# A change to a kernel

A Trainium2 kernel in raw Bass. Each change is traced through the code before it is run; then its result is given, and at the end why.

## The inputs

The reference program's inputs, by name, type and shape:

~~~text
dense_ctx: float32 [2048, 16]
ids: int32 [2048, 40]
tbl_0: float32 [125000, 64]
tbl_1: float32 [1000, 64]
tbl_2: float32 [12500, 64]
tbl_3: float32 [1000, 64]
tbl_4: float32 [125000, 64]
tbl_5: float32 [1250, 64]
tbl_6: float32 [125000, 64]
tbl_7: float32 [1250, 64]
tbl_8: float32 [1000, 64]
tbl_9: float32 [1000, 64]
tbl_10: float32 [1000, 64]
tbl_11: float32 [1000, 64]
tbl_12: float32 [1000, 64]
tbl_13: float32 [1000, 64]
tbl_14: float32 [1000, 64]
tbl_15: float32 [1250, 64]
tbl_16: float32 [1250, 64]
tbl_17: float32 [12500, 64]
tbl_18: float32 [1000, 64]
tbl_19: float32 [1000, 64]
tbl_20: float32 [1250, 64]
tbl_21: float32 [1000, 64]
tbl_22: float32 [1000, 64]
tbl_23: float32 [1250, 64]
tbl_24: float32 [12500, 64]
tbl_25: float32 [12500, 64]
tbl_26: float32 [12500, 64]
tbl_27: float32 [1250, 64]
tbl_28: float32 [1000, 64]
tbl_29: float32 [1000, 64]
tbl_30: float32 [12500, 64]
tbl_31: float32 [1250, 64]
tbl_32: float32 [12500, 64]
tbl_33: float32 [1250, 64]
tbl_34: float32 [1250, 64]
tbl_35: float32 [1250, 64]
tbl_36: float32 [1250, 64]
tbl_37: float32 [1250, 64]
tbl_38: float32 [1250, 64]
tbl_39: float32 [1250, 64]
W_top1: float32 [796, 512]
b_top1: float32 [512]
W_top2: float32 [512, 256]
b_top2: float32 [256]
W_top3: float32 [256, 1]
L0_rec_W: float32 [780, 64, 64]
~~~

## The kernel

This version passes the check below. Parts that the changes do not touch are left out, as marked.

~~~python
import concourse.bass as bass
from concourse import mybir
from contextlib import ExitStack
import itertools
BATCH, FIELDS, DIM = 2048, 40, 64
PAIRS = FIELDS * (FIELDS - 1) // 2
DENSE, H1, H2 = 16, 512, 256
P = 128
CB = 512
CHUNKS = BATCH // CB
SUB = CB // P
T = FIELDS // 2
FT = 4
FF = 2 * FT
KEPT = 6
MORE = range(2 * FT, 2 * KEPT)
FIRST_X = 30
XS = range(FIRST_X, FIRST_X + (T - 2 * FT) // 2)
KIND = (0, 0, 1, 1)
ROW_REST = 4
ROW_RING = 3
REDUCE_LAG = 3
VECTOR_RING = 3
VECTOR_EVERY = 5
VECTOR_SPACE = 10
POOL_RING = 2
POOL_EVERY = (4, 4, 4, 2)
LEVELS = (32, 16, 8, 4, 2, 1)
MADE = (2, 3)
MADE_FIELDS = range(2 * MADE[0], 2 * MADE[1] + 2)
CHOICES, CHOICE_ROWS = 8, 125
TABLE_PARTS = ((0, 112), (112, CHOICE_ROWS))
FIELD_ORDER = [0, 1, 2, 3, 8, 9, 10, 11, 4, 5, 6, 7] + list(range(12, FIELDS))
TILE = 32
TILES = P // TILE
SUMB = 2
PRING = 6
LAG = 4
UBUF = 3
GRING = 3
SLOT = 4
WRING = 7
PIECE_RING = 3
HUBS = (FT, KEPT)
SWAPS = (T, T + 1)
HUB_OF = dict(zip(SWAPS, HUBS))
ROLES = {FT: KEPT, FT + 1: KEPT + 1, KEPT: FT, KEPT + 1: FT + 1, SWAPS[0]: SWAPS[1]}
EARLY = 9
SINGLE = range(4, 10)
EARLY_EVERY = 2
ZTWO = 2
EMB_RING = 12
TSTEPS = T // 2
M1, M2 = H1 // P, H2 // P
TOP_GROUPS = M1 + M2 + 1
TOP_FIRST = 20
TOP_EVERY = 19
TURN_LAG = 8
HOLD = 2
TRANSPOSE_LEAD = 2
LANDING = (11, 17, 18, 18)
FIRST_PART = 44
FIRST_STEPS = 2
CHUNK_STEPS = {1: (115, 3.9), 2: (277, 4.9), 3: (477, 4.9)}
POOL_FROM = 275
def pair(i, j):
    return i * FIELDS - i * (i + 1) // 2 + (j - i - 1)
def pair_of(a, b):
    return pair(*sorted((FIELD_ORDER[a], FIELD_ORDER[b])))
def field(t, half):
    return 2 * HUB_OF[t] + 1 - half if t in HUB_OF else 2 * t + half
def make_columns(kind):
    hub, swap = HUBS[0], SWAPS[0]
    columns = []
    for t in range(hub + 1, T):
        new = [("col", k, t) for k in range(hub + 1, t) if kind == 0 or t < 2 * FT or k not in (KEPT, KEPT + 1)]
        if t % 4 == 3:
            first = len(columns) % 2
            s = t - 3
            own = s == hub
            halves = [("half", s, s + 1, s + 1 if own else hub, hub), ("half", s + 2, s + 3, swap, swap)]
            low = [(s + 2, s + 1), (s + 3, s + 3)] if own else [(s + 1, s), (s + 2, s + 1), (s + 3, s + 3)]
            high = [(s + 1, s + 2), (s + 2, s + 3)] if own else [(s, s), (s + 1, s + 2), (s + 2, s + 3)]
            hubs = [("hub",) + x + y + (hub,) for x, y in zip(low, high)]
            new = new[:first] + halves + hubs + new[first:]
        columns += new
    if kind:
        columns = [x[:1] + tuple(ROLES.get(t, t) for t in x[1:]) for x in columns]
    return columns
def banks_of(step):
    return step[1:3] if step[0] == "half" else (step[5], step[5]) if step[0] == "hub" else (step[2], step[2])
def moving(step, h, e):
    if step[0] == "half":
        return step[1 + h] if h != e else step[3 + h]
    return step[1 + 2 * h + e] if step[0] == "hub" else step[1]
def fields_of(step, h, e):
    return field(moving(step, h, e), h), field(banks_of(step)[h], e)
RUNS = {0: (((6, 0, 5), (4, 5, 6), (6, 6, 8)), ((7, 0, 6), (5, 6, 8))),
        1: (((4, 0, 4), (2, 4, 5), (0, 5, 6), (2, 6, 8)), ((5, 0, 4), (3, 4, 6), (1, 6, 8)))}
AGAINST = {0: range(FF), 1: [f % FT for f in range(FF)]}
for j, x in enumerate(XS):
    a, b = 2 * FT + 2 * j, 2 * FT + 2 * j + 1
    RUNS[x] = tuple(((2 * a + h, 0, len(MORE)), (2 * b + h, len(MORE), FF)) for h in (0, 1))
    AGAINST[x] = [*MORE, *MORE]
ROW_TILES = list(range(FT, T)) + [0, 1]
ALL_ROWS = ROW_TILES + list(XS)
def runs_of(t):
    return RUNS[t] if t in RUNS else tuple(((2 * t + h, 0, FF),) for h in (0, 1))
def row_pairs(t):
    out, seen = [], set()
    for runs in runs_of(t):
        for at, first, last in runs:
            for f in AGAINST.get(t, range(FF))[first:last]:
                new = f != at and (at, f) not in seen and (f, at) not in seen and (t not in RUNS or f < at or f == at + 1)
                seen.add((at, f))
                out.append((at, f) if new else None)
    return out
def tiles_used(step):
    if step[0] == "two":
        return tiles_used(step[1]) + tiles_used(step[2])
    if step[0] == "row":
        return sorted({at // 2 for runs in runs_of(step[1]) for at, _, _ in runs})
    tiles = {*banks_of(step), *(moving(step, h, e) for h in (0, 1) for e in (0, 1))}
    return sorted({HUB_OF.get(t, t) for t in tiles})
def make_row_steps(kind):
    tiles = [1, 0]
    for t in range(FT, T):
        tiles.append(t)
        if kind and t > 2 * FT and t % 2:
            tiles.append(XS[(t - 2 * FT) // 2])
    return [("row", t, s) for t in tiles for s in range(SUB)]
COLUMN_STEPS = [make_columns(kind) for kind in (0, 1)]
ROW_STEPS = [make_row_steps(kind) for kind in (0, 1)]
N_COLUMNS = [len(x) for x in COLUMN_STEPS]
PARTS = 2
def make_whole(kind):
    steps, rows = [], list(ROW_STEPS[kind])
    count = len(rows)
    every = (N_COLUMNS[kind] - ROW_REST) / count
    for m, step in enumerate(COLUMN_STEPS[kind]):
        while rows and m >= (count - len(rows)) * every:
            assert max(tiles_used(rows[0])) <= max(max(tiles_used(x)) for x in COLUMN_STEPS[kind][:m + 1])
            steps.append(rows.pop(0))
        steps.append(step)
    assert not rows
    return steps
# ... lines 147 to 160 left out
def spread(columns, rows):
    every = (len(columns) + 1) / (len(rows) + 1)
    out = []
    for m in range(len(columns) + 1):
        count = len(rows) if m == len(columns) else min(len(rows), int((m + 1) / every))
        out += rows[sum(x[0] == "row" for x in out):count]
        out += columns[m:m + 1]
    return out
FIRST = make_first()
N = len(FIRST)
STEPS = [FIRST] + [make_whole(kind) for kind in KIND[1:]]
assert all(len(x) == N for x in STEPS)
COLUMNS = [[n for n, s in enumerate(steps) if s[0] != "row"] for steps in STEPS]
ROWS = [[n for n, s in enumerate(steps) if s[0] == "row"] for steps in STEPS]
COLUMN_COUNT = [N_COLUMNS[kind] for kind in KIND]
assert [len(x) for x in COLUMNS] == COLUMN_COUNT
COLUMNS_BEFORE = [sum(COLUMN_COUNT[:c]) for c in range(CHUNKS)]
GROUPS = 2
LAST_GROUP = GROUPS - 1
ROW_BLOCK = 2 * GROUPS
ROW_BLOCKS = -(-len(ALL_ROWS) * 2 * FF // P)
ZG = ROW_BLOCK + ROW_BLOCKS
H2_BLOCK = 2
DENSE_AT = len(ROW_TILES) * 2 * FF
def parts(c):
    return range(PARTS) if c == 0 else range(1)
def samples(c, q):
    width = CB // len(parts(c))
    return slice(q * width, (q + 1) * width)
def blocks_of(c, q):
    count = SUB // len(parts(c))
    return range(q * count, (q + 1) * count)
def part_of(c, n):
    return n * len(parts(c)) // N
def stream(c, q):
    return q if c == 0 else PARTS - 1 + c
STREAMS = stream(CHUNKS - 1, 0) + 1
assert all(count % SLOT == 0 for count in N_COLUMNS)
STREAM_KINDS = [KIND[c] for c in range(CHUNKS) for _ in parts(c)]
SLOTS = [(kind, x) for kind in STREAM_KINDS for x in range(N_COLUMNS[kind] // SLOT)]
FIRST_SLOT = [sum(N_COLUMNS[kind] // SLOT for kind in STREAM_KINDS[:x]) for x in range(STREAMS)]
def given_slot(x):
    kind, at = SLOTS[x]
    return kind * N_COLUMNS[0] // SLOT + at
def column_of(c, n):
    return len(parts(c)) * COLUMNS[c].index(n) % COLUMN_COUNT[c]
def slot_of(c, n):
    return FIRST_SLOT[stream(c, part_of(c, n))] + column_of(c, n) // SLOT
def make_pieces():
    out = []
    for c in range(CHUNKS):
        for n in ROWS[c]:
            x = stream(c, part_of(c, n)), STEPS[c][n][1]
            if x not in out:
                out.append(x)
    return out
PIECES = make_pieces()
PIECE = {x: i for i, x in enumerate(PIECES)}
def piece_of(c, n):
    return PIECE[stream(c, part_of(c, n)), STEPS[c][n][1]]
SLOT_DONE = {slot_of(c, n): c * N + n for c in range(CHUNKS) for n in COLUMNS[c]}
PIECE_DONE = {piece_of(c, n): c * N + n for c in range(CHUNKS) for n in ROWS[c]}
def make_loads():
    out = [(SLOT_DONE.get(x - WRING, -1), 2 * x / WRING, "slot", x) for x in range(len(SLOTS))]
    out += [(PIECE_DONE.get(x - PIECE_RING, -1), 2 * x / PIECE_RING - 1, "piece", x) for x in range(len(PIECES))]
    return [x[2:] for x in sorted(out)]
LOADS = make_loads()
Z_FIRST = (0, P // 2)
assert Z_FIRST[1] % (SUMB * PARTS) == 0
def group_at(m):
    return max(g for g in range(GROUPS) if Z_FIRST[g] <= m)
def make_places(kind):
    out, count = [], [0] * GROUPS
    for m in range(N_COLUMNS[kind]):
        g = group_at(m)
        sums = []
        for halves in (((0, 0), (0, 1)), ((1, 0), (1, 1))):
            k = count[g]
            count[g] += 1
            sums += [(h, e, e, k % TILES, k // TILES) for h, e in halves]
        out.append(sums)
    assert max(count) <= P
    return out
PLACES = [make_places(kind) for kind in (0, 1)]
Z_LAST = {}
for kind in (0, 1):
    for m, sums in enumerate(PLACES[kind]):
        for h, e, bank, cg, r in sums:
            Z_LAST[kind, group_at(m), bank, cg] = m, h, e
ROWS_SUMMED = max(TILE * cg + r + 1 for m, sums in enumerate(PLACES[1]) if group_at(m) for _, _, _, cg, r in sums)
FREE_ROWS = P - ROWS_SUMMED
assert 2 * FREE_ROWS >= DENSE
def rows_summed(c, g):
    return ROWS_SUMMED if KIND[c] and g == LAST_GROUP else P
def make_batches():
    out = []
    for c in range(CHUNKS):
        width = len(parts(c))
        batches = []
        for q in parts(c):
            for g in range(GROUPS):
                end = Z_FIRST[g + 1] if g < LAST_GROUP else COLUMN_COUNT[c]
                for m in range(Z_FIRST[g], end, SUMB * width):
                    batches.append((q, g, range(m, min(m + SUMB * width, end))))
        out.append(batches)
    return out
BATCHES = make_batches()
SUMS_BEFORE = [sum(len(BATCHES[x]) for x in range(c)) for c in range(CHUNKS)]
def last_product(c, j):
    q, _, columns = BATCHES[c][j]
    return (q * COLUMN_COUNT[c] + columns[-1]) // len(parts(c))
PRODUCT_SUMMED = {}
# ... lines 273 to 276 left out
Z_GROUPS = {}
for c in range(CHUNKS):
    for j, (q, g, _) in enumerate(BATCHES[c]):
        Z_GROUPS[c, g, q] = j
Z_ORDER = list(Z_GROUPS)
TOPS = [(1, m) for m in range(M1)] + [(2, m) for m in range(M2)] + [(3, 0)]
assert len(TOPS) == TOP_GROUPS
def make_needs():
    needs = {}
    for c in range(CHUNKS):
        for n, s in enumerate(STEPS[c]):
            for t in tiles_used(s):
                needs.setdefault((c, part_of(c, n), t // 2), n)
    return needs
NEEDS = make_needs()
def make_emb_last():
    out = {}
    for c in range(CHUNKS):
        for n, step in enumerate(STEPS[c]):
            for t in tiles_used(step):
                out[c, t // 2] = c * N + n
    return out
EMB_LAST = make_emb_last()
def emb_at(c, t):
    return (c * TSTEPS + t // 2) % EMB_RING * 2 + t % 2
def emb_before(c, i):
    x = c * TSTEPS + i - EMB_RING
    return EMB_LAST[divmod(x, TSTEPS)] if x >= 0 else None
def reduced_in(c, which):
    return sum(x < (c + 1) * N for x in which)
def issue_step(c, q, f, s):
    if c == 0 and q == 0:
        return 0
    f += blocks_of(c, q).index(s) / len(blocks_of(c, q))
    i, j = int(f // 4), f % 4
    here = NEEDS[c, q, i]
    before = NEEDS[c, q, i - 1] if i else here - 4
    in_time = c * N + before + j * (here - before) / 4 - 14
    begin, every = CHUNK_STEPS[c] if c else (FIRST_PART, FIRST_STEPS)
    steady = begin + every * f
    return max(1, int(min(in_time, steady)))
def tiles_at(c, t, q):
    return range(t, t + (1 if (c, q) == (0, 0) and t in SINGLE else 2))
def make_transposes():
    out = []
    for c in range(CHUNKS):
        for q in parts(c):
            new, t = [], 0
            while t < T:
                new.append((c, t, q))
                t += len(tiles_at(c, t, q))
            out += sorted(new, key=lambda x: x != (0, MADE[0], 0))
    return out
TRANSPOSES = make_transposes()
TURN_OF = {(c, x, q): n for n, (c, t, q) in enumerate(TRANSPOSES) for x in tiles_at(c, t, q)}
def turned(c, step, q):
    return max(TURN_OF[c, t, q] for t in tiles_used(step))
def make_transpose_steps():
    out = []
    for c, t, q in TRANSPOSES:
        i = t // 2
        need = c * N + min(n for n, s in enumerate(STEPS[c]) if part_of(c, n) == q and {*tiles_at(c, t, q)} & {*tiles_used(s)})
        if c == 0 and q == 0:
            at = max(need - TRANSPOSE_LEAD, 0)
        else:
            issued = issue_step(c, q, 4 * i + 3, blocks_of(c, q)[-1])
            at = min(need - TRANSPOSE_LEAD, issued + LANDING[c])
            if emb_before(c, i) is not None:
                at = max(at, emb_before(c, i) + 2)
# ... lines 346 to 348 left out
TRANSPOSE_STEPS = make_transpose_steps()
def make_top_steps():
    out = []
    for c in range(1, CHUNKS):
        at = [x for x, *_ in TRANSPOSE_STEPS if c * N + TOP_FIRST <= x < (c + 1) * N - TOP_EVERY][:TOP_GROUPS]
        while len(at) < TOP_GROUPS:
            at.append(at[-1] + TOP_EVERY)
        out += at
    return out
TOP_STEPS = make_top_steps()
def make_reducers():
    rows = [c * N + n for c in range(CHUNKS) for n in ROWS[c]]
    early = [x for x in rows if x < N // PARTS and max(tiles_used(FIRST[x])) <= EARLY]
    on_vector = set(early[EARLY_EVERY - 1::EARLY_EVERY])
    on_vector.update([x for x in rows if x < N and x not in early][VECTOR_EVERY - 1::VECTOR_EVERY])
    for at in TOP_STEPS:
        on_vector.update([x for x in rows if x < at and x // N == at // N][-VECTOR_RING:])
    on_pool = set()
    for c, every in enumerate(POOL_EVERY):
        others = [x for x in rows if x >= POOL_FROM and x // N == c and x not in on_vector]
        on_pool.update(others[every - 1::every])
    return [x for x in rows if x not in on_vector and x not in on_pool], sorted(on_vector), sorted(on_pool)
ON_SCALAR, ON_VECTOR, ON_POOL = make_reducers()
def make_gathers():
    order, rings, counts = [], {}, {}
    filled = {}
    for c in range(CHUNKS):
        for q in parts(c):
            for t in range(T):
                if (c, q) == (0, 0) and t in MADE:
                    continue
                place = ("first", t)
                if t >= KEPT:
                    rings[c, q, t] = len(rings)
                    place = ("ring", rings[c, q, t] % GRING)
                filled[place] = filled.get(place, 0) + 2 * len(blocks_of(c, q))
                counts[c, q, t] = filled[place]
                order.append((c, q, t))
    return order, rings, counts
GATHERS, RING_USE, GATHERED = make_gathers()
RING_ORDER = list(RING_USE)
def make_order():
    out = []
    transposes = list(TRANSPOSE_STEPS)
    sums = [(c, j) for c in range(CHUNKS) for j in range(len(BATCHES[c]))]
    reduces, turns = [], []
    def add_sum():
        at, j = sums.pop(0)
        out.append(("sum", at, j))
        q, g, _ = BATCHES[at][j]
        if Z_GROUPS[at, g, q] == j:
            out.append(("copy z", at, g, q))
    for c in range(CHUNKS):
        for n in range(N):
            while transposes and transposes[0][0] <= c * N + n:
                out.append(("transpose",) + transposes.pop(0)[1:])
                if out[-1][1:] == (0, 0, 0):
                    out.append(("back",))
            if c * N + n in TOP_STEPS:
                out.append(("top", c - 1, TOP_STEPS.index(c * N + n) % TOP_GROUPS))
            out.append(("pairs", c, n))
            if n in ROWS[c]:
                at = c * N + n
                visits = [x for x in TOP_STEPS if at < x <= at + VECTOR_SPACE and x // N == c]
                reduces.append((min(visits) - 1 if at in ON_VECTOR and visits else at + REDUCE_LAG, c, n))
                reduces.sort()
            while reduces and reduces[0][0] <= c * N + n:
                _, at, r = reduces.pop(0)
                out.append(("reduce", at, r))
                if c * N + n >= at * N + ROWS[at][-1] and not any(x[1] == at for x in reduces):
                    turns += [(c * N + n + (x + 1) * TURN_LAG, at, x) for x in (0, 1)]
            while turns and turns[0][0] <= c * N + n:
                out.append(("turn",) + turns.pop(0)[1:])
            while sums and sums[0][0] * N + COLUMNS[sums[0][0]][last_product(*sums[0])] + LAG <= c * N + n:
                add_sum()
    out += [("reduce", at, r) for _, at, r in reduces]
    while sums:
        add_sum()
    if reduces:
        turns += [(0, CHUNKS - 1, x) for x in (0, 1)]
    out += [("turn",) + turn[1:] for turn in turns]
    out += [("top", CHUNKS - 1, group) for group in range(TOP_GROUPS)]
    return out
def make_room(order):
    out, held, ahead = [], [], []
    for i, o in enumerate(order):
        if o[0] == "reduce" and o[1] * N + o[2] in ON_SCALAR:
            steps, j = 0, i + 1
            while j < len(order) and steps < HOLD and order[j][0] not in ("transpose", "top", "turn", "copy z"):
                steps += order[j][0] == "pairs"
                j += 1
            if held or j < len(order) and steps < HOLD and order[j][0] != "turn":
                held.append(o)
                continue
        if o[0] == "turn":
            out += held
            held = []
        out.append(o)
        if o[0] in ("transpose", "top", "copy z") and (i + 1 == len(order) or order[i + 1][0] != "top"):
            out += held
            held = []
    return out + held
ORDER = make_room(make_order())
def make_pool_order():
    out = [(issue_step(c, q, 2 * t + e, s), "gather", c, q, t, e, s)
           for c, q, t in GATHERS for e in (0, 1) for s in blocks_of(c, q)]
    for x in ON_POOL:
        place = max([i for i, o in enumerate(out) if o[0] <= x + 1], default=-1) + 1
        out.insert(place, (x + 1, "reduce", x))
    return [o[1:] for o in out]
POOL_ORDER = make_pool_order()
USES = [o for o in ORDER if o[0] in ("pairs", "transpose", "back", "turn", "top")]
BUFFER = {o: i % UBUF for i, o in enumerate(USES)}
BEFORE = {o: USES[i - UBUF] if i >= UBUF else None for i, o in enumerate(USES)}
Z_COPIES = [o[1:] if o[0] == "copy z" else (o[1], ROW_BLOCK + 2 * o[2], 0) for o in ORDER if o[0] in ("copy z", "turn")]
Z_COPY = {x: i + 1 for i, x in enumerate(Z_COPIES)}
def pair_tower(nc, ids, first_ids, tables, w_pairs, w_rows, dense, dense_rows, w1, b1, w2, b2, w3, y):
    f32 = mybir.dt.float32
    i32, u32 = mybir.dt.int32, mybir.dt.uint32
    ALU = mybir.AluOpType
    ACT = mybir.ActivationFunctionType
    ctx = ExitStack()
    with ctx:
        def sb(name, shape, dt=f32):
            return ctx.enter_context(nc.sbuf_tensor(name, shape, dt))
        def sem(name):
            return ctx.enter_context(nc.semaphore(name))
        weights = sb("weights", [P, WRING, SLOT, P])
        row_weights = sb("row_weights", [P, PIECE_RING, FF * DIM])
        index = sb("index", [P, CHUNKS * SUB * FIELDS], i32)
        first_fields = sb("first_fields", [P, 2, SUB, FF * DIM])
        more_fields = sb("more_fields", [P, 2, SUB, len(MORE) * DIM])
        gathered = sb("gathered", [P, GRING, SUB, P])
        emb = sb("emb", [P, 2 * EMB_RING, CB])
        emb_swap = sb("emb_swap", [P, 2, CB])
        prod = sb("prod", [P, PRING, 2, CB])
        row_prod = sb("row_prod", [P, ROW_RING, 2, FF * DIM])
        row_prod_p = sb("row_prod_p", [P, POOL_RING, 2, FF * DIM])
        row_prod_v = sb("row_prod_v", [P, VECTOR_RING, 2, FF * DIM])
        row_sums = sb("row_sums", [P, 2, SUB, ROW_BLOCKS * P])
        z = sb("z", [P, ZG + ZTWO, CB])
        h1 = sb("h1", [P, M1, CB])
        h2 = z[:, H2_BLOCK:H2_BLOCK + M2, :]
        ysb = h1[:, 0, 0:P]
        w12s = sb("w12s", [P, 2, ZG, P])
        w3s = sb("w3s", [P, M2, TILE])
        b1s = sb("b1s", [P, M1])
        b2s = sb("b2s", [P, M2])
        ident = sb("ident", [P, P])
        numbers = sb("numbers", [P, CHOICES], i32)
        number_floats = sb("number_floats", [P, CHOICES])
        made_tables = h1
        made_ids = z[:, 4:6, :].bitcast(i32)
        id_floats = z[:, 6:8, :]
        band = sb("band", [P, 2 * TILE - 1])
        ones = sb("ones", [1, P])
        u = ctx.enter_context(nc.psum_tensor("u", [P, UBUF, 2, CB], f32))
        zacc = ctx.enter_context(nc.psum_tensor("zacc", [P, 2, CB], f32))
        index_loaded = sem("index_loaded")
        rest_loaded = sem("rest_loaded")
        small_loaded = sem("small_loaded")
        w12_loaded = [sem(f"w12_loaded{i}") for i in (0, 1)]
        dense_loaded = [sem(f"dense_loaded{c}") for c in range(CHUNKS)]
        ids_loaded = sem("ids_loaded")
        tables_loaded = [sem(f"tables_loaded{i}") for i in (0, 1)]
        numbers_made = sem("numbers_made")
        floats_made = sem("floats_made")
        ids_spread = sem("ids_spread")
        choices_made = sem("choices_made")
        choices_read = sem("choices_read")
        rows_back = sem("rows_back")
        fields_made = sem("fields_made")
        ident_made = sem("ident_made")
        band_made = sem("band_made")
# ... lines 523 to 530 left out
        rows_reduced_v = sem("rows_reduced_v")
        rows_reduced_p = sem("rows_reduced_p")
        halved = sem("halved")
        rows_turned = sem("rows_turned")
        u_ready = sem("u_ready")
        prod_ready = sem("prod_ready")
        sums_done = sem("sums_done")
        z_copied = sem("z_copied")
        top_ready = sem("top_ready")
        top_copied = sem("top_copied")
        out_stored = sem("out_stored")
        block = ctx.enter_context(nc.Block())
        def z_blocks(c, q, count=1):
            first = q + (ZG * (c % 2) if q < ZTWO else 0)
            return z[:, first:first + count, :]
        def load_table(engine, i):
            rows = tables[MADE_FIELDS[i]].rearrange("(p k) d -> p (k d)", p=CHOICE_ROWS)
            for first, last in TABLE_PARTS:
                engine.dma_start(made_tables[first:last, i, :], rows[first:last, :]).then_inc(tables_loaded[i // 2], 16)
        def kept(c, s, t):
            fields, at = (first_fields, t) if t < FT else (more_fields, t - FT)
            return fields[:, c % 2, s, at * P:(at + 1) * P]
        @block.sync
        def _(sp):
            first = len(blocks_of(0, 0)) * FIELDS
            sp.dma_start(index[:, 0:first], ids[:, 0:first]).then_inc(index_loaded, 16)
            for i in (0, 1):
                load_table(sp, i)
            for i, (kind, x) in enumerate(LOADS):
                if i == WRING + PIECE_RING:
                    sp.dma_start(index[:, first:], ids[:, first:]).then_inc(rest_loaded, 16)
                if kind == "slot":
                    if x >= WRING:
                        sp.wait_ge(u_ready, SLOT_DONE[x - WRING] + 1)
                    sp.dma_start(weights[:, x % WRING, :, :], w_pairs[given_slot(x), :, :, :]).then_inc(w_loaded[x % WRING], 16)
                else:
                    if x >= PIECE_RING:
                        sp.wait_ge(u_ready, PIECE_DONE[x - PIECE_RING] + 1)
                    sp.dma_start(row_weights[:, x % PIECE_RING, :], w_rows[ALL_ROWS.index(PIECES[x][1]), :, :]
                                 ).then_inc(piece_loaded[x % PIECE_RING], 16)
        @block.gpsimd
        def _(pool):
            pool.memset(ident[:, :], 0.0).then_inc(ident_made, 1)
            pool.wait_ge(ident_made, 1)
            pool.affine_select(out=ident[:, :], in_=ident[:, :], compare_op=ALU.not_equal, fill=1.0, base=0,
                               pattern=[[-1, P]], channel_multiplier=1).then_inc(ident_made, 1)
            pool.iota(numbers[:, :], pattern=[[1, CHOICES]], base=0, channel_multiplier=CHOICES).then_inc(numbers_made, 1)
            pool.wait_ge(index_loaded, 16)
            def gather(c, q, t, e, s):
                first = e == 0 and s == blocks_of(c, q)[0]
                if first and (c, q, t) == (0, 1, 0):
                    pool.wait_ge(rest_loaded, 16)
                if first and t < KEPT:
                    if c >= 2 and t == 0:
                        pool.wait_ge(prod_ready, (c - 2) * N + ROWS[c - 2][-1] + 1)
                    if c >= 2:
                        pool.wait_ge(rows_transposed, TURN_OF[c - 2, t, len(parts(c - 2)) - 1] + 1)
                elif first and RING_USE[c, q, t] >= GRING:
                    at, part, tile = RING_ORDER[RING_USE[c, q, t] - GRING]
                    pool.wait_ge(rows_transposed, TURN_OF[at, tile, part] + 1)
                if issue_step(c, q, 2 * t + e, s):
                    pool.wait_ge(prod_ready, issue_step(c, q, 2 * t + e, s))
                col = (c * SUB + s) * FIELDS + 2 * t + e
                if t < KEPT:
                    to = kept(c, s, t)[:, e * DIM:(e + 1) * DIM]
                    done = first_gathered[t]
                else:
                    to = gathered[:, RING_USE[c, q, t] % GRING, s, e * DIM:(e + 1) * DIM]
                    done = rows_gathered[RING_USE[c, q, t] % GRING]
                pool.indirect_dma_start(
                    out=to, out_offset=None, in_=tables[2 * t + e],
                    in_offset=bass.IndirectOffsetOnAxis(ap=index[:, col:col + 1].bitcast(u32), axis=0),
                ).then_inc(done, 16)
            def reduce_row(at):
                c, n = divmod(at, N)
                r = ON_POOL.index(at)
                pool.wait_ge(prod_ready, at + 1)
                if c >= 2 and at == min(x for x in ON_POOL if x >= c * N):
                    pool.wait_ge(rows_turned, 2 * (c - 1))
                _, t, s = STEPS[c][n]
                q = 2 * ALL_ROWS.index(t) * FF
                x = row_prod_p[:, r % POOL_RING, :, :].rearrange("p h (f d) -> p (h f) d", d=DIM)
                for i, width in enumerate(LEVELS):
                    if i:
                        pool.wait_ge(halved, r * (len(LEVELS) - 1) + i)
                    last = i == len(LEVELS) - 1
                    to = row_sums[:, c % 2, s, q:q + 2 * FF].unsqueeze(2) if last else x[:, :, 0:width]
                    nc.gpsimd.tensor_tensor(to, x[:, :, 0:width], x[:, :, width:2 * width], ALU.add
                                            ).then_inc(rows_reduced_p if last else halved, 1)
            for o in POOL_ORDER:
                if o[0] == "gather":
                    gather(*o[1:])
                else:
                    reduce_row(o[1])
        @block.scalar
        def _(act):
            act.dma_start(made_ids[0:1, :, :], first_ids).then_inc(ids_loaded, 16)
            for i in (2, 3):
                load_table(act, i)
            act.dma_start(w3s[:, :, :], w3).then_inc(small_loaded, 16)
            act.dma_start(b1s[:, :], b1).then_inc(small_loaded, 16)
            act.dma_start(b2s[:, :], b2).then_inc(small_loaded, 16)
            def load_w12(x):
                c, group = divmod(x, TOP_GROUPS - 1)
                if group < M1:
                    act.dma_start(w12s[:, x % 2, :, :], w1[KIND[c], group, :, :, :]).then_inc(w12_loaded[x % 2], 16)
                else:
                    act.dma_start(w12s[:, x % 2, 0:M1, :], w2[group - M1, :, :, :]).then_inc(w12_loaded[x % 2], 16)
            def load_dense(c):
                if not KIND[c]:
                    act.dma_start(row_sums[:, c % 2, :, DENSE_AT:DENSE_AT + DENSE], dense[:, c * SUB:(c + 1) * SUB, :]
                                  ).then_inc(dense_loaded[c], 16)
            load_dense(0)
            load_dense(1)
            def copy_emb(c, t, q, o):
                act.wait_ge(rows_transposed, TURN_OF[c, t, q] + 1)
                i = t // 2
                if emb_before(c, i) is not None:
                    act.wait_ge(prod_ready, emb_before(c, i) + 1)
                at = samples(c, q)
                hub = HUBS[KIND[c]]
                if hub in tiles_at(c, t, q):
                    if c >= 2:
                        act.wait_ge(prod_ready, (c - 1) * N)
                    for h in (0, 1):
                        to, of = slice((1 - h) * DIM, (2 - h) * DIM), slice(h * DIM, (h + 1) * DIM)
                        nc.scalar.activation(emb_swap[to, c % 2, at], u[of, BUFFER[o], hub - t, at], ACT.Copy)
                first, count = emb_at(c, t), len(tiles_at(c, t, q))
                nc.scalar.activation(emb[:, first:first + count, at], u[:, BUFFER[o], 0:count, at], ACT.Copy
                                     ).then_inc(emb_ready, 1)
            def copy_back(o):
                act.wait_ge(rows_back, 1)
                at = blocks_of(0, 0)
                nc.scalar.activation(first_fields[:, 0, at.start:at.stop, MADE[0] * P:(MADE[1] + 1) * P],
                                     u[:, BUFFER[o], 0:len(at), 0:len(MADE) * P], ACT.Copy).then_inc(fields_made, 1)
            def copy_z(c, g, q):
                act.wait_ge(sums_done, SUMS_BEFORE[c] + Z_GROUPS[c, g, q] + 1)
                free_z(c, 2 * g)
                at = samples(c, q)
                rows = rows_summed(c, g)
                nc.scalar.activation(z_blocks(c, 2 * g, 2)[0:rows, :, at], zacc[0:rows, :, at], ACT.Copy).then_inc(z_copied, 1)
            def free_z(c, q):
                if c and q >= ZTWO:
                    act.wait_ge(top_ready, (c - 1) * TOP_GROUPS +
                                (TOP_GROUPS if H2_BLOCK <= q < H2_BLOCK + M2 else M1))
            def copy_turned(c, x, o):
                act.wait_ge(rows_turned, 2 * c + x + 1)
                first = ROW_BLOCK + 2 * x
                free_z(c, first)
                if x == 1 and not KIND[c]:
                    for h in (0, 1):
                        ins = nc.scalar.activation(z[h * DIM:(h + 1) * DIM, first, :], u[0:DIM, BUFFER[o], 0, :], ACT.Copy)
                else:
                    ins = nc.scalar.activation(z[:, first:first + 2 - x, :], u[:, BUFFER[o], 0:2 - x, :], ACT.Copy)
                ins.then_inc(z_copied, 1)
                if x == 1 and c + 2 < CHUNKS:
                    load_dense(c + 2)
            def reduce_rows(c, n):
                act.wait_ge(prod_ready, c * N + n + 1)
                r = ON_SCALAR.index(c * N + n)
                if c >= 2 and c * N + n == min(x for x in ON_SCALAR if x >= c * N):
                    act.wait_ge(rows_turned, 2 * (c - 1))
                _, t, s = STEPS[c][n]
                slot = r % ROW_RING
                for h in (0, 1):
                    for f in range(FF):
                        q = (2 * ALL_ROWS.index(t) + h) * FF + f
                        x = row_prod[:, slot, h, f * DIM:(f + 1) * DIM]
                        last = nc.scalar.activation(x, x, ACT.Copy, accum_out=row_sums[:, c % 2, s, q:q + 1])
                last.then_inc(rows_reduced, 1)
            def copy_top(c, group, o):
# ... lines 702 to 708 left out
                if layer < 3:
                    to, bias = (h1, b1s) if layer == 1 else (h2, b2s)
                    to = to[:, m, :]
                    if layer == 1 and not KIND[c]:
                        to = to.rearrange("p (h s) -> p h s", h=2)
                        acc = u[:, BUFFER[o], :, 0:CB // 2]
                    nc.scalar.activation(to, acc, ACT.Relu, bias=bias[:, m:m + 1]).then_inc(top_copied, 1)
                    next_load = c * (TOP_GROUPS - 1) + group + 2
                    if next_load < CHUNKS * (TOP_GROUPS - 1):
# ... lines 718 to 725 left out
            for o in ORDER:
# ... lines 727 to 733 left out
                elif o[0] == "copy z":
                    copy_z(o[1], o[2], o[3])
                elif o[0] == "reduce" and o[1] * N + o[2] in ON_SCALAR:
                    reduce_rows(o[1], o[2])
                elif o[0] == "turn":
# ... lines 739 to 743 left out
        def _(dve):
            dve.memset(band[:, :], 0.0).then_inc(band_made, 1)
            dve.wait_ge(band_made, 1)
            dve.memset(band[:, TILE - 1:TILE], 1.0).then_inc(band_made, 1)
            dve.memset(row_sums[:, :, :, DENSE_AT + DENSE:(ROW_BLOCKS - 1) * P + DIM], 0.0).then_inc(sums_cleared, 1)
            dve.memset(ones[:, :], 1.0).then_inc(floats_made, 1)
            dve.wait_ge(numbers_made, 1)
# ... lines 751 to 760 left out
            def multiply(c, n, o):
# ... lines 762 to 765 left out
                if step[0] == "row":
# ... lines 767 to 770 left out
                    else:
                        x = first_fields[:, c % 2, s:s + 1, :].broadcast_to([P, 2, FF * DIM])
                    if c * N + n in ON_VECTOR:
                        r = ON_VECTOR.index(c * N + n)
                        result = row_prod_v[:, r % VECTOR_RING, :, :]
                        if r >= VECTOR_RING:
                            dve.wait_ge(rows_reduced_v, r - VECTOR_RING + 1)
                    elif c * N + n in ON_POOL:
                        r = ON_POOL.index(c * N + n)
                        result = row_prod_p[:, r % POOL_RING, :, :]
                        if r >= POOL_RING:
                            dve.wait_ge(rows_reduced_p, r - POOL_RING + 1)
                    else:
                        r = ON_SCALAR.index(c * N + n)
                        result = row_prod[:, r % ROW_RING, :, :]
                        if r >= ROW_RING:
                            dve.wait_ge(rows_reduced, r - ROW_RING + 1)
                    if n == min(x for x in ROWS[c] if part_of(c, x) == q):
                        for t in range(FT):
                            if (c, q, t) in GATHERED:
                                dve.wait_ge(first_gathered[t], GATHERED[c, q, t] * 16)
                            else:
                                dve.wait_ge(fields_made, 1)
                    if t in XS and n == min(x for x in ROWS[c] if STEPS[c][x][1] in XS):
                        for tile in range(FT, KEPT):
                            dve.wait_ge(first_gathered[tile], GATHERED[c, q, tile] * 16)
                    if len(x.shape) == len(products.shape) and x.shape[1] == 4:
                        result = result.rearrange("p h (i s) -> p (h i) s", i=2)
                    nc.vector.tensor_tensor(result, products, x, ALU.mult).then_inc(prod_ready, 1)
                    return
                m = COLUMNS[c].index(n)
# ... lines 802 to 805 left out
                if step[0] == "two":
                    width = CB // PARTS
                    at = samples(c, q)
                    t, last = (emb_at(c, banks_of(x)[0]) for x in step[1:3])
                    if step[1][0] == "half":
                        x = emb[:, t:t + 4, at].rearrange("p (i h) s -> p h i s", h=2)
                        products = products.rearrange("p h (i s) -> p h i s", s=width)
                        result = result.rearrange("p h (i s) -> p h i s", s=width)
                    elif t == last:
                        x = emb[:, t:t + 1, at].broadcast_to([P, 4, width])
                        products = products.rearrange("p h (i s) -> p (h i) s", s=width)
                        result = result.rearrange("p h (i s) -> p (h i) s", s=width)
                    else:
                        x = emb[:, t:last + 1:last - t, at].unsqueeze(1).broadcast_to([P, 2, 2, width])
                        products = products.rearrange("p h (i s) -> p h i s", s=width)
                        result = result.rearrange("p h (i s) -> p h i s", s=width)
                else:
                    t = emb_at(c, banks_of(step)[0])
                    if step[0] == "half":
                        x = emb[:, t:t + 2, :]
                    else:
                        x = emb[:, t:t + 1, :].broadcast_to([P, 2, CB])
                nc.vector.tensor_tensor(result, products, x, ALU.mult).then_inc(prod_ready, 1)
            def reduce_row(c, n):
                dve.wait_ge(prod_ready, c * N + n + 1)
                if c >= 2 and c * N + n == min(x for x in ON_VECTOR if x >= c * N):
                    dve.wait_ge(rows_turned, 2 * (c - 1))
                _, t, s = STEPS[c][n]
                q = 2 * ALL_ROWS.index(t) * FF
                x = row_prod_v[:, ON_VECTOR.index(c * N + n) % VECTOR_RING, :, :].rearrange("p h (f d) -> p (h f) d", d=DIM)
                nc.vector.tensor_reduce(row_sums[:, c % 2, s, q:q + 2 * FF], x,
                                        mybir.AxisListType.X, ALU.add).then_inc(rows_reduced_v, 1)
            for o in ORDER:
                if o[0] == "pairs":
                    multiply(o[1], o[2], o)
                elif o[0] == "reduce" and o[1] * N + o[2] in ON_VECTOR:
                    reduce_row(o[1], o[2])
        @block.tensor
        def _(pe):
            def buffer_free(o):
# ... lines 846 to 848 left out
                if last[0] == "pairs":
                    pe.wait_ge(prod_ready, last[1] * N + last[2] + 1)
                elif last[0] == "transpose":
                    pe.wait_ge(emb_ready, TURN_OF[last[1:]] + 1)
# ... lines 853 to 858 left out
            def transpose_step(c, first, q, b):
                for h, t in enumerate(tiles_at(c, first, q)):
                    if t < KEPT:
                        pe.wait_ge(first_gathered[t], GATHERED[c, q, t] * 16)
                    else:
                        ring = RING_USE[c, q, t] % GRING
                        pe.wait_ge(rows_gathered[ring], GATHERED[c, q, t] * 16)
                    for s in blocks_of(c, q):
                        x = kept(c, s, t) if t < KEPT else gathered[:, ring, s, :]
                        last = nc.tensor.transpose(u[:, b, h, s * P:(s + 1) * P], x, ident[:, :])
                last.then_inc(rows_transposed, 1)
            def make_step(b):
# ... lines 871 to 874 left out
                for i in (0, 1):
                    pe.wait_ge(tables_loaded[i], 2 * len(TABLE_PARTS) * 16)
                width = CB // PARTS
                for k in range(CHOICES):
                    pe.wait_ge(choices_made, k + 1)
                    for i in range(len(MADE_FIELDS)):
                        h, e = divmod(i, 2)
                        last = nc.tensor.matmul(u[e * DIM:(e + 1) * DIM, b, h, 0:width],
                                                made_tables[0:CHOICE_ROWS, i, k * DIM:(k + 1) * DIM],
                                                prod[0:CHOICE_ROWS, k % PRING, h, e * width:(e + 1) * width],
                                                start=(k == 0), stop=(k == CHOICES - 1))
                    if k < CHOICES - 1:
                        last.then_inc(choices_read, 1)
                last.then_inc(rows_transposed, 1)
            def back_step(b):
                pe.wait_ge(emb_ready, TURN_OF[0, MADE[0], 0] + 1)
                for s, (h, t) in itertools.product(blocks_of(0, 0), enumerate(MADE)):
                    last = nc.tensor.transpose(u[:, b, s, h * P:(h + 1) * P], emb[:, emb_at(0, t), s * P:(s + 1) * P],
                                               ident[:, :])
                last.then_inc(rows_back, 1)
            seen = set()
            def pair_step(c, n, b):
                step = STEPS[c][n]
                q = part_of(c, n)
                if step[0] == "row":
                    x = piece_of(c, n)
                    if ("piece", x) not in seen:
                        seen.add(("piece", x))
                        pe.wait_ge(piece_loaded[x % PIECE_RING], (x // PIECE_RING + 1) * 16)
                else:
                    x = slot_of(c, n)
                    if ("slot", x) not in seen:
                        seen.add(("slot", x))
                        pe.wait_ge(w_loaded[x % WRING], (x // WRING + 1) * 16)
                last = turned(c, step, q)
                if ("turned", last) not in seen:
                    seen.add(("turned", last))
                    pe.wait_ge(emb_ready, last + 1)
                if step[0] == "row":
# ... lines 914 to 923 left out
                columns = step[1:3] if step[0] == "two" else [step]
                for i, part in enumerate(columns):
                    unit = (column_of(c, n) + i) % SLOT
                    to = samples(c, i) if step[0] == "two" else slice(0, CB)
                    for h, g in itertools.product((0, 1), range(TILES)):
                        half = slice(h * DIM, (h + 1) * DIM)
                        of = slice(g * TILE, (g + 1) * TILE)
                        t = moving(part, h, g * TILE // DIM)
                        y = emb_swap[half, c % 2, samples(c, q)] if t in HUB_OF else emb[half, emb_at(c, t), samples(c, q)]
                        last = nc.tensor.matmul(u[of, b, h, to], weights[half, x % WRING, unit, of], y, start=True, stop=True)
                last.then_inc(u_ready, 1)
            def sum_step(c, j):
                q, g, columns = BATCHES[c][j]
                pe.wait_ge(prod_ready, c * N + COLUMNS[c][last_product(c, j)] + 1)
                before = Z_ORDER.index((c, g, q)) - 1
                if before >= 0 and (j == 0 or BATCHES[c][j - 1][:2] != (q, g)):
# ... lines 940 to 949 left out
            def turn_rows(c, x, b):
                pe.wait_ge(rows_reduced, reduced_in(c, ON_SCALAR))
                pe.wait_ge(rows_reduced_v, reduced_in(c, ON_VECTOR))
                if reduced_in(c, ON_POOL):
                    pe.wait_ge(rows_reduced_p, reduced_in(c, ON_POOL))
                if x == 1 and not KIND[c]:
                    pe.wait_ge(dense_loaded[c], 16)
                for g in range(2 - x):
                    first = (2 * x + g) * P
                    rows = P if x == 0 or KIND[c] else DIM
                    for s in range(SUB):
                        last = nc.tensor.transpose(u[0:rows, b, g, s * P:(s + 1) * P],
                                                   row_sums[:, c % 2, s, first:first + rows], ident[:, :])
                last.then_inc(rows_turned, 1)
            def top_group(c, group, b):
                layer, m = TOPS[group]
# ... lines 966 to 1018 left out
def z_rows(kind):
    out = []
    for m, s in enumerate(COLUMN_STEPS[kind]):
        for h, e, bank, cg, r in PLACES[kind][m]:
            row = (2 * group_at(m) + bank) * P + TILE * cg + r
            out.append((row, pair_of(*fields_of(s, h, e))))
    for r, t in enumerate(ALL_ROWS if kind else ROW_TILES):
        out += [(ROW_BLOCK * P + r * 2 * FF + i, pair_of(*x)) for i, x in enumerate(row_pairs(t)) if x]
    assert sorted(p for _, p in out) == list(range(PAIRS))
    return out
def dense_row(kind, i):
    return 2 * LAST_GROUP * P + i // FREE_ROWS * P + ROWS_SUMMED + i % FREE_ROWS if kind else ROW_BLOCK * P + DENSE_AT + i
def kernel(**inputs):
# ... lines 1032 to 1036 left out
    def given(name, a):
        a = np.ascontiguousarray(a)
        arrays[name] = a
        return nc.dram_tensor(name, a.shape, mybir.dt.from_np(a.dtype), kind="ExternalInput").ap()
# ... lines 1041 to 1047 left out
    def matrix(at, other):
        x = w[pair_of(at, other)]
        return x if FIELD_ORDER[at] < FIELD_ORDER[other] else x.T
    columns = COLUMN_STEPS[0] + COLUMN_STEPS[1]
    w_pairs = np.zeros((2, DIM, len(columns), P), w.dtype)
    for m, step in enumerate(columns):
        for h, e in itertools.product((0, 1), (0, 1)):
            w_pairs[h, :, m, e * DIM:(e + 1) * DIM] = matrix(*fields_of(step, h, e))
    w_pairs = given("w_pairs", w_pairs.reshape(P, len(columns) // SLOT, SLOT, P).transpose(1, 0, 2, 3))
    w_rows = np.zeros((len(ALL_ROWS), 2, DIM, FF, DIM), w.dtype)
    for r, t in enumerate(ALL_ROWS):
        for i, x in enumerate(row_pairs(t)):
            if x:
                w_rows[r, i // FF, :, i % FF, :] = matrix(*x)
    w_rows = given("w_rows", w_rows.reshape(len(ALL_ROWS), P, FF * DIM))
    top1 = np.asarray(inputs["W_top1"])
    w1 = np.zeros((2, ZG * P, H1), top1.dtype)
# ... lines 1065 to 1083 left out
    y = nc.dram_tensor("y", (BATCH, 1), mybir.dt.float32, kind="ExternalOutput").ap()
# ... lines 1085 to 1088 left out
~~~

## The check

Each version is built for the chip and then run in the instruction-level simulator with its race detector on. The run must end, and the outputs must be finite and agree with the reference within bounds. A version can fail by a data race, a semaphore race, a deadlock, NaN or inf, wrong values, a read of memory that it has not written, or a refusal by the build. The simulator fills memory that was never written with NaN and refuses most reads of bytes that still belong to an earlier tile.

## Change 1, to the kernel above

~~~diff
--- before.py
+++ after.py
@@ -26,6 +26,7 @@
 POOL_RING = 2
 POOL_EVERY = (4, 4, 4, 2)
 LEVELS = (32, 16, 8, 4, 2, 1)
+LEVEL_SPACE = 10
 MADE = (2, 3)
 MADE_FIELDS = range(2 * MADE[0], 2 * MADE[1] + 2)
 CHOICES, CHOICE_ROWS = 8, 125
@@ -454,7 +455,11 @@
            for c, q, t in GATHERS for e in (0, 1) for s in blocks_of(c, q)]
     for x in ON_POOL:
         place = max([i for i, o in enumerate(out) if o[0] <= x + 1], default=-1) + 1
-        out.insert(place, (x + 1, "reduce", x))
+        for i in range(len(LEVELS)):
+            out.insert(place, (x + 1, "reduce", x, i))
+            place += 1
+            if place < len(out) and out[place][0] <= x + LEVEL_SPACE:
+                place += 1
     return [o[1:] for o in out]
 POOL_ORDER = make_pool_order()
 USES = [o for o in ORDER if o[0] in ("pairs", "transpose", "back", "turn", "top")]
@@ -601,27 +606,28 @@
                     out=to, out_offset=None, in_=tables[2 * t + e],
                     in_offset=bass.IndirectOffsetOnAxis(ap=index[:, col:col + 1].bitcast(u32), axis=0),
                 ).then_inc(done, 16)
-            def reduce_row(at):
+            def reduce_row(at, i):
                 c, n = divmod(at, N)
                 r = ON_POOL.index(at)
-                pool.wait_ge(prod_ready, at + 1)
-                if c >= 2 and at == min(x for x in ON_POOL if x >= c * N):
-                    pool.wait_ge(rows_turned, 2 * (c - 1))
+                if i == 0:
+                    pool.wait_ge(prod_ready, at + 1)
+                    if c >= 2 and at == min(x for x in ON_POOL if x >= c * N):
+                        pool.wait_ge(rows_turned, 2 * (c - 1))
+                else:
+                    pool.wait_ge(halved, r * (len(LEVELS) - 1) + i)
                 _, t, s = STEPS[c][n]
                 q = 2 * ALL_ROWS.index(t) * FF
                 x = row_prod_p[:, r % POOL_RING, :, :].rearrange("p h (f d) -> p (h f) d", d=DIM)
-                for i, width in enumerate(LEVELS):
-                    if i:
-                        pool.wait_ge(halved, r * (len(LEVELS) - 1) + i)
-                    last = i == len(LEVELS) - 1
-                    to = row_sums[:, c % 2, s, q:q + 2 * FF].unsqueeze(2) if last else x[:, :, 0:width]
-                    nc.gpsimd.tensor_tensor(to, x[:, :, 0:width], x[:, :, width:2 * width], ALU.add
-                                            ).then_inc(rows_reduced_p if last else halved, 1)
+                width = LEVELS[i]
+                last = i == len(LEVELS) - 1
+                to = row_sums[:, c % 2, s, q:q + 2 * FF].unsqueeze(2) if last else x[:, :, 0:width]
+                nc.gpsimd.tensor_tensor(to, x[:, :, 0:width], x[:, :, width:2 * width], ALU.add
+                                        ).then_inc(rows_reduced_p if last else halved, 1)
             for o in POOL_ORDER:
                 if o[0] == "gather":
                     gather(*o[1:])
                 else:
-                    reduce_row(o[1])
+                    reduce_row(o[1], o[2])
         @block.scalar
         def _(act):
             act.dma_start(made_ids[0:1, :, :], first_ids).then_inc(ids_loaded, 16)
~~~

### Trace

1. The hunks, in order.
 - Hunk 1 adds `LEVEL_SPACE = 10`, which is read only in `make_pool_order`.
 - Hunk 2 makes six entries `(x + 1, "reduce", x, i)` per Pool row and steps `place` over a gather after each, if that gather's key is at most `x + LEVEL_SPACE`.
 - Hunk 3 turns `reduce_row` into one level per call, touching `row_prod_p`, `row_sums`, `prod_ready`, `rows_turned`, `halved` and `rows_reduced_p`.
 - Hunk 4 passes the level through.

2. Do the per-level waits still hold? Level 0 keeps `pool.wait_ge(prod_ready, at + 1)` and the `rows_turned` wait. Level i waits for `halved` at `r * 5 + i`, and five levels of each row increment it. That count requires that rows never interleave. The next row's `place` is one past the last entry whose key is at most its x + 1, and all of the earlier row's levels have smaller keys. So row r's six levels precede row r + 1's, and the values agree.

3. Are operands or the data between levels disturbed? The slices and widths are as before. The added neighbours are gathers, which write `first_fields`, `more_fields` or `gathered`, none of which is `row_prod_p`. The `halved` wait between levels remains, which the Trainium skill asks for where one Pool instruction reads what another core wrote. The data side closes on that wait.

4. What does a gather between levels add? It carries `pool.wait_ge(prod_ready, issue_step(...))`, and the Pool queue runs in order, so level 5 of row x now starts only after that wait. On the other side, the product for Pool row r runs `dve.wait_ge(rows_reduced_p, r - POOL_RING + 1)` with `POOL_RING = 2`. Question: can a gather inside row x wait for a product that itself waits for row x?

5. Step layout of chunk 3 (kind 1). The columns per t from 6 to 19 are 1, 6, 1, 2, 3, 9, 5, 6, 7, 13, 9, 10, 11, 17, which is 100. Rows are 24 tiles × 4 = 96, so N = 196, agreeing with kind 0's 124 + 72. `every` = (100 − 4) / 96 = 1.0, so row k is at n = 2k and column k at n = 2k + 1 while rows last. Chunk 3 starts at 588, with rows at 588, 590, 592 and so on.

6. Pool rows of chunk 3. `POOL_EVERY[3]` is 2, applied to rows not on Vector. In this chunk `on_vector` takes only the three rows before each top step. Top steps are at least 588 + 20 = 608, so Vector rows start no earlier than 602. The printed lines of `make_transpose_steps` give transposes at 607 (below 608) and then 612 + 18 = 630, so the first Vector rows are 624, 626 and 628. Part of that function is left out; the printed part is what this rests on. The Pool rows therefore begin 590, 594, 598, 602, 606. They are consecutive in `ON_POOL`, so product 602 needs row 594's last level.

7. Gather keys of chunk 3: `steady` is 477 + 4.9f, with f in quarters. From f = 23.5: 592, 593, 594, 595, 597, 598, 599, 600, 601, 603, 604. Does `in_time` lower any? For i = 5, tiles 8 and 10 are first needed at n = 15 and 21, giving 589 + 1.5j, or 594.25 at f = 23.5 against 592.15. For i = 6, first need is n = 45, giving 595 + 6j, or 605.5 at f = 25.75 against 603.175. The steady values stand.

8. Row 590. Chunk 2 takes every fourth row, at least 8 steps apart. Even a last row at 582 would consume gathers 584, 586, 587, 588 and 589, so nothing spills over. `place` for 590 follows every key up to 591. The order is L0, 592, L1, 593, L2, 594, L3, 595, L4, 597, L5. The largest wait is `prod_ready` 597, meaning product 596. Row 590 blocks product 598, so this row completes.

9. Row 594. Keys up to 595 include row 590's L5 (key 591), which now lies behind gather 597. So 594 starts there: L0, 598, L1, 599, L2, 600, L3, 601, L4, 603, L5. Each gather passes the limit 594 + 10 = 604. Five gathers span about six steps while rows come every four, so the position drifts later.

10. Following gather 603 (f = 25.75, t = 12, e = 1, s = 3): it waits for `prod_ready` at 603. Products increment it once each in order, so product 602 must finish. Step 602 is Pool row r, and Vector first executes the wait for `rows_reduced_p` at r − 1, which is met only by level 5 of row 594. That level stands behind gather 603 on the Pool queue. Product 602 waits for row 594, row 594 for gather 603, and gather 603 for product 602.

11. Does another engine break the ring? `rows_reduced_p` is incremented only by the Pool's last level, and the printed product increments of `prod_ready` come only from Vector in step order. Neither can move. Before the change all six levels of 594 stood ahead of gather 597, so the ring was absent there.

12. Other places. Chunk 2's ring reaches back about 16 steps and chunk 1's further, so five gathers of about 1.2 steps stay short of it. Ring gathers also wait for transposes a few steps ahead, as with key 624 and the transpose at 630, but that lies beyond the cycle already found.

13. Weighing: operands, counts and data order hold. The cycle at steps 594, 602 and 603 does not depend on timing, since it is made of in-order queues and exact counts. The forecast is a deadlock in chunk 3.

Verdict before the run: it deadlocks (chance of passing: 4 in 100).

### Result

The version deadlocked.

~~~text
DeadlockException: Deadlock detected!
simulate(): machine quiescent with 6 timeline(s) still parked — deadlock:
  Core 0: DVE waits for PL, PL waits for DVE.
  Core 0: DVE is stuck at I-9714 (TensorTensor, kernel.py:805): rows_reduced_p (Sem145) is 27 and must be >= 28. PL I-3191 (TensorTensor, kernel.py:624) would add 1, but comes 2 instructions after I-3188, where PL is stuck; 35 more instructions would add to it.
  Core 0: PL is stuck at I-3188 (RegisterMove, just before kernel.py:605): prod_ready (Sem149) is 602 and must be >= 603. DVE I-9714 (TensorTensor, kernel.py:805) would add 1, but DVE is stuck at it; 181 more instructions would add to it.
  Core 0: ACT is stuck at I-6746 (EventSemaphore, just before kernel.py:665): rows_transposed (Sem141) is 48 and must be >= 49. PE I-20631 (Matmult, kernel.py:874) would add 1, but comes 25 instructions after I-20603, where PE is stuck; 4 more instructions would add to it.
  Core 0: PE is stuck at I-20603 (EventSemaphore, just before kernel.py:939): prod_ready (Sem149) is 602 and must be >= 603. DVE I-9714 (TensorTensor, kernel.py:805) would add 1, but DVE is stuck at it; 181 more instructions would add to it.
  Core 0: SP is stuck at I-469 (DMACopy, kernel.py:574): u_ready (Sem148) is 605 and must be >= 611. PE I-20611 (Matmult, kernel.py:939) would add 1, but comes 8 instructions after I-20603, where PE is stuck; 178 more instructions would add to it.
~~~

## Trying a fix

Steps 9 and 10 found it. `rows_reduced_p` at 27, needing 28, is product 602 waiting for row 594; `prod_ready` at 602, needing 603, is gather 603 ahead of that row's last level. The bound `x + LEVEL_SPACE` ignores `POOL_RING` and the ring gathers' transpose waits; it must respect both.

~~~diff
--- before.py
+++ after.py
@@ -451,13 +451,20 @@
     return out + held
 ORDER = make_room(make_order())
+def gather_wait(at, _, c, q, t, e, s):
+    if t < KEPT or e or s != blocks_of(c, q)[0] or RING_USE[c, q, t] < GRING:
+        return at
+    chunk, part, tile = RING_ORDER[RING_USE[c, q, t] - GRING]
+    turn = ("transpose",) + TRANSPOSES[TURN_OF[chunk, tile, part]]
+    return max(at, sum(o[0] == "pairs" for o in ORDER[:ORDER.index(turn)]))
 def make_pool_order():
     out = [(issue_step(c, q, 2 * t + e, s), "gather", c, q, t, e, s)
            for c, q, t in GATHERS for e in (0, 1) for s in blocks_of(c, q)]
-    for x in ON_POOL:
+    for r, x in enumerate(ON_POOL):
+        limit = min([x + LEVEL_SPACE] + ON_POOL[r + POOL_RING:r + POOL_RING + 1])
         place = max([i for i, o in enumerate(out) if o[0] <= x + 1], default=-1) + 1
         for i in range(len(LEVELS)):
             out.insert(place, (x + 1, "reduce", x, i))
             place += 1
-            if place < len(out) and out[place][0] <= x + LEVEL_SPACE:
+            if place < len(out) and gather_wait(*out[place]) <= limit:
                 place += 1
     return [o[1:] for o in out]
~~~

A gather now enters row r only if its product wait, and for a ring gather the transpose's place in `ORDER`, lies no later than `ON_POOL[r + POOL_RING]`. For row 594 that is 602, so gather 603 stays behind the last level. Gathers keep their order and never move later than in the passing version. Before chunk 3 the turn stands at least 11 steps after the last row, beyond the limit of 10; in chunk 3 it stands after every product. The risk is a wait hidden in left-out lines. Chance of passing: 88 in 100.

The patched version passed the check.

The run confirms that bounding the interleaving by the ring removes the deadlock; the patched version was not run on a chip. It cures the fault and keeps gathers between levels. It gives up later ones, such as gather 603 inside row 594. The transpose part of `gather_wait` was not tested alone, and its bound is slightly stricter than needed, since a transpose needs only products a few steps back.

## Why change 1 failed

The deciding rule comes from the code's in-order queues and waits: a gather may stand between the levels of Pool row r only if all it waits for can finish before the product of row r + `POOL_RING`. Before the change all six levels stood ahead of every gather keyed above x + 1. The Trainium skill's strict FIFO for GpSimd and Vector gives a chip the same cycle, so it would hang (not run).

The trace in hindsight. The decisive step is 10, and steps 9 and 11, on which it rests, hold. Step 1 miscounts the hunks: the diff prints three, and the third holds both the new `reduce_row` and its call.

Step 6 leaned on the partly omitted `make_transpose_steps`. The message supports its result: 27 rows done and 36 still to come make 63 Pool rows, 37 of them in chunk 3, which fits seven top steps of three Vector rows each.

Step 12 raised the transpose waits of ring gathers without following them. The patched version bounds those too, but no run showed a fault there, and the failing run stopped before key 624.

To carry over. When work on an in-order queue is split and waiting instructions are put between its pieces, compare the furthest product those waits need, directly or through another engine, with the first product that the unfinished work blocks, through its ring or through another engine, at the densest spacing.
